# A change to a kernel

A Trainium2 kernel in raw Bass. Each change is traced through the code before it is run; then its result is given, and at the end why.

## The inputs

From the reference program:

~~~python
kernel_name = 'mk_gps_d1_gnn_r8_9501a9'
~~~

The reference program's inputs, by name, type and shape:

~~~text
x: float32 [6250, 256]
src: int32 [100000]
dst: int32 [100000]
edge_weight: float32 [100000]
L0_gnn_W: float32 [4, 256, 64]
L0_gnn_a_self: float32 [4, 64]
L0_gnn_a_neigh: float32 [4, 64]
L0_gnn_bias: float32 [4, 64]
L0_mix_w_qkv: float32 [256, 1536]
L0_mix_w_out: float32 [512, 256]
L0_mix_b_out: float32 [256]
L0_ffn_gate_w: float32 [256, 16]
L0_ffn_gate_b: float32 [16]
L0_ffn_w1: float32 [16, 256, 512]
L0_ffn_b1: float32 [16, 512]
L0_ffn_w2: float32 [16, 512, 256]
L0_ffn_b2: float32 [16, 256]
L0_ffn_gamma: float32 [256]
L0_ffn_beta: float32 [256]
~~~

## The kernel

This version passes the check below. Parts that the changes do not touch are left out, as marked.

~~~python
import math
from contextlib import ExitStack
import concourse.bass as bass
from concourse import mybir
P = 128
ALU = mybir.AluOpType
ACT = mybir.ActivationFunctionType
AX = mybir.AxisListType.X
F32 = mybir.dt.float32
I32 = mybir.dt.int32
U32 = mybir.dt.uint32
BF16 = mybir.dt.bfloat16
EPS = 1e-5
ds = bass.ds
# ... lines 15 to 37 left out
FAR = 2.0 ** 100
FAR = 2.0 ** 100
def nodes_and_sort(nc, ctx, a, m):
    N, D = a["x"].shape
    H, _, FO = a["W"].shape
    HF = H * FO
# ... lines 44 to 50 left out
    FEAT = HF + 2 * H
    X, ident = m["X"], m["ident"]
    E = a["src"].shape[0]
# ... lines 54 to 59 left out
    def sb(name, shape, dt=F32):
        return ctx.enter_context(nc.sbuf_tensor(name, shape, dt))
# ... lines 62 to 82 left out
    attn = inside(6 * width + PAIRS * P, 2, HF)
    assert PAIRS * P + 2 * HF + 512 <= 2 * width
# ... lines 85 to 89 left out
    wtmp = sb("wtmp", [P, HF])
# ... lines 91 to 102 left out
    feat_sb = sb("feat_sb", [P, 2, HF + H])
# ... lines 104 to 110 left out
    mask = inside(6 * width + PAIRS * P + 2 * HF, 512)
# ... lines 112 to 163 left out
    early, slots, at, spare = [], [[] for _ in range(NT)], 0, EARLY
# ... lines 165 to 168 left out
    for i in range(NT):
        spare = min(spare + SLOT - (STATS if i % GT == 2 and i // GT + 1 < GROUPS else 0.0), 2 * SLOT)
        while at < len(plan) and cost[plan[at][0]] <= spare:
            if plan[at][0] == "turn" and slots[i]:
                break
            slots[i].append(plan[at])
# ... lines 175 to 193 left out
    with nc.Block() as block:
        @block.sync
        def _(sp):
            sp.wait_ge(e_zero, 4)
            done = WHOLE * P
            rows, over = (E - done) // P, (E - done) % P
            for name, t in (("src", srcb), ("dst", dstb), ("ew", wgt[:, 0, :])):
                sp.dma_start(t[:, 0:WHOLE], a[name][0:done].rearrange("(p f) -> p f", f=WHOLE)).then_inc(e_in, 16)
                sp.dma_start(t[0:rows, WHOLE:WIDE], a[name][done:done + rows * P].rearrange("(p f) -> p f", f=P)).then_inc(e_in, 16)
                sp.dma_start(t[rows:rows + 1, WHOLE:WHOLE + over],
                             a[name][done + rows * P:E].rearrange("(u f) -> u f", u=1)).then_inc(e_in, 16)
# ... lines 205 to 239 left out
            def chain(ins):
                split.step(ins)
                pool.wait_ge(split.sem, split.value())
# ... lines 243 to 248 left out
        def copy_weights(act, entry):
            kind, k, arg, buf, late, without, n = entry
            if kind == "swap":
                cols = slice(0, live(k, arg >= 7))
# ... lines 253 to 256 left out
                nc.scalar.activation(wgt[:, 1 - buf, cols], wgt[:, buf, cols], ACT.Copy).then_inc(w_copied, 1)
        def weights_back(act, entry, during):
# ... lines 259 to 262 left out
            if during:
                act.wait_ge(w_turned, 2 * n["turn"] + 1)
                nc.scalar.activation(to[:, 0:512], p_s[:], ACT.Copy).then_inc(w_back, 1)
                act.wait_ge(w_turned, 2 * n["turn"] + 2)
                if arg:
                    width = live(k, True) - 512
                    nc.scalar.activation(to[:, 512:512 + width], p_s[:, 0:width], ACT.Copy).then_inc(w_back, 1)
                else:
                    ins = nc.scalar.activation(to[:, 512:WHOLE], p_s[:, 0:256], ACT.Copy)
                    if not without:
                        ins = nc.scalar.activation(to[0:LATE, WHOLE:WIDE], p_s[0:LATE, 256:384], ACT.Copy)
                    ins.then_inc(w_back, 1)
            else:
                act.wait_ge(w_turned, 2 * n["turn"] + 2)
                width = live(k, True) if arg else WHOLE
                ins = nc.scalar.activation(to[:, 0:width], p_vv[:, 0:width], ACT.Copy)
                if not arg and not without:
                    ins = nc.scalar.activation(to[0:LATE, WHOLE:WIDE], p_vv[0:LATE, WHOLE:WIDE], ACT.Copy)
                ins.then_inc(w_back, 2)
        @block.scalar
        def _(act):
            act.dma_start(wqkv[:], a["wqkv"].rearrange("(b p) n -> p b n", p=P)).then_inc(w_in, 16)
            for h in range(H):
                act.dma_start(wgat[:, :, h * FO:(h + 1) * FO],
                              a["W"][h].rearrange("(b p) o -> p b o", p=P)).then_inc(w_in, 16)
            act.dma_start(attn[:, 1, :], a["a_self"].rearrange("(u h) o -> u (h o)", u=1).to_broadcast([P, HF])).then_inc(w_in, 16)
            act.dma_start(attn[:, 0, :], a["a_neigh"].rearrange("(u h) o -> u (h o)", u=1).to_broadcast([P, HF])).then_inc(w_in, 16)
            act.dma_start(wout[:], a["w_out"].rearrange("(g p) n -> p g n", p=P)).then_inc(w_in, 16)
            act.dma_start(bout[:], a["b_out"].rearrange("(u n) -> u n", u=1)).then_inc(w_in, 16)
            def spread(g):
                t = slice(tiles_of(g)[0], tiles_of(g)[-1] + 1)
# ... lines 294 to 298 left out
            for g in range(PAIRS):
                act.wait_ge(wq_turned, g + 1)
                nc.scalar.activation(wqT[:, g, :], p_first[g % 2][:, 0:D], ACT.Copy).then_inc(wqT_copied, 1)
            def copy_t(i):
# ... lines 303 to 306 left out
                nc.scalar.activation(xnT_s[:, i % 2, :, :], p_t[:, 0:D].rearrange("p (b n) -> p b n", b=KB),
                                     ACT.Copy).then_inc(t_copied, 1)
            def stage(i):
# ... lines 310 to 312 left out
                nc.scalar.activation(table[:, i, :], p_f[:, HF + H:FEAT], ACT.Copy)
                nc.scalar.activation(feat_sb[:, i % 2, :], p_f[:, 0:HF + H], ACT.Copy).then_inc(f_staged, 1)
            def squares_of(i):
# ... lines 316 to 319 left out
                nc.scalar.activation(k_sb[:, i % KB3, :], p_k[par], ACT.Copy).then_inc(k_copied, 1)
# ... lines 321 to 324 left out
            def roots(i):
# ... lines 326 to 328 left out
                nc.scalar.activation(std[:, i % 2, :], var[:, i % 2, :], ACT.Sqrt, bias=eps[:, 0:1],
                                     scale=1.0 / 64).then_inc(std_made, 1)
            spread(0)
            copy_t(0)
            for i in range(NT):
# ... lines 334 to 336 left out
                for at, entry in enumerate(slots[i]):
# ... lines 338 to 341 left out
                if not slots[i] and i:
# ... lines 343 to 347 left out
            for g in range(PAIRS):
                act.wait_ge(t_done, g + 1)
                nc.scalar.activation(t_sb[:, g, :], p_v[g % 2][:, 0:D], ACT.Copy).then_inc(tt_copied, 1)
            act.wait_ge(g_done, 1)
            for b in range(KB):
                nc.scalar.activation(G[:, b, :], p_k[b][:, 0:D], ACT.Copy, scale=1.0 / N).then_inc(g_copied, 1)
# ... lines 354 to 357 left out
        def _(dve):
            def chain(ins):
                link.step(ins)
                dve.wait_ge(link.sem, link.value())
# ... lines 362 to 376 left out
            def weights_prepared():
                dve.wait_ge(w_in, 16 * (5 + H))
                for b in range(KB):
# ... lines 380 to 382 left out
                    chain(nc.vector.tensor_tensor(kv, kv, wmean[:].unsqueeze(2).to_broadcast([P, 2 * MH, 64]), ALU.subtract))
                for b in range(KB):
                    for s in range(2):
                        w = wgat[:, b, 0:HF]
                        chain(nc.vector.tensor_tensor(wtmp[:], w, attn[:, s, :], ALU.mult))
                        chain(nc.vector.tensor_reduce(wgat[:, b, HF + s * H:HF + (s + 1) * H],
                                                      wtmp[:].rearrange("p (h o) -> p h o", o=FO), AX, ALU.add))
                dve.sem_inc(weights_done, 1)
            def take_stats(g):
                tiles = tiles_of(g)
                t = slice(tiles[0], tiles[-1] + 1)
# ... lines 394 to 408 left out
            def invert(g):
                t = slice(tiles_of(g)[0], tiles_of(g)[-1] + 1)
# ... lines 411 to 439 left out
            def sign(entry):
                kind, k, _, buf, late, without, n = entry
                after(n)
                cols = key[:, buf, :]
                if k == 1:
                    parts = [halves(cols, 1)[0]]
                elif k < 7:
                    v = cols.rearrange("p (g b a c) -> p g b a c", b=2, a=2, c=1 << (k - 1))
                    parts = [v[:, :, 0, 1, :], v[:, :, 1, 0, :]]
                elif k == 7:
                    parts = [halves(cols, 6)[0]]
                elif k == 15:
                    parts = [cols[:, 128:384], cols[:, 640:WHOLE]]
                elif k == 16:
                    parts = [cols[:, 256:WHOLE]]
                elif k == LOG:
                    parts = [cols[:, 0:512]]
                else:
                    width = LIVE if k < 11 else WHOLE
                    v = cols[:, 0:width].rearrange("p (g b a c) -> p g b a c", b=2, a=2, c=1 << (k - 8))
                    parts = [v[:, :, 0, 1, :], v[:, :, 1, 0, :]]
                    if k == 11:
                        parts.append(cols[:, WHOLE:WHOLE + LATE // 2])
                for part in parts:
                    ins = nc.vector.tensor_scalar(part, part, -1.0, None, ALU.mult)
                if k == 7:
                    ins.then_inc(half_signed, 1)
                    dve.wait_ge(half_signed, 1)
                    ins = nc.vector.tensor_scalar(cols, cols, parity[:, 0:1], None, ALU.mult)
                ins.then_inc(signed, 1)
                dve.wait_ge(signed, n["sign"] + 1)
            def swap(entry):
# ... lines 472 to 477 left out
                if turned and bit == 9:
                    both = [(slice(0, LIVE - 512), slice(512, LIVE), slice(0, LIVE - 512))]
                    kept = slice(LIVE - 512, 512)
                elif turned and bit == 8:
                    both = [(slice(0, 256), slice(256, 512), slice(0, 256)),
                            (slice(512, 512 + LATE), slice(WHOLE, LIVE), slice(256, 256 + LATE))]
                    kept = slice(512 + LATE, WHOLE)
                else:
                    whole = WHOLE if turned and k >= 16 and bit >= 4 else width
                    both, kept = [], slice(whole, LIVE) if whole < width else None
# ... lines 488 to 504 left out
                if whole:
                    ins = nc.vector.copy_predicated(
                        paired(w2[:, 0:whole], bit),
                        mk.bitcast(U32).unsqueeze(2).to_broadcast([P, whole >> (bit + 1), 2, 1 << bit]),
# ... lines 509 to 525 left out
            def scale_v(i):
# ... lines 527 to 532 left out
                nc.vector.tensor_tensor(v_sb[:, i % KB3, :].rearrange("p (h o) -> p h o", o=64),
                                        p_v[par].rearrange("p (h o) -> p h o", o=64),
                                        rkv[:, par, :].unsqueeze(2).to_broadcast([P, MH, 64]), ALU.mult).then_inc(v_scaled, 1)
# ... lines 536 to 540 left out
            for i in range(NT):
                if i % GT == 4 and i // GT + 1 < GROUPS:
                    invert(i // GT + 1)
                for entry in slots[i][0:1]:
# ... lines 545 to 547 left out
                for entry in slots[i][1:2]:
# ... lines 549 to 551 left out
                for entry in slots[i][2:]:
# ... lines 553 to 558 left out
            for half in range(2):
                r = slice(half * 64, half * 64 + 64)
# ... lines 561 to 567 left out
        def _(pe):
# ... lines 569 to 640 left out
            def dots(i):
                pe.wait_ge(k_copied, i + 1)
                pe.wait_ge(v_scaled, i + 1)
                for g in range(PAIRS):
                    cols = slice(g * P, (g + 1) * P)
                    last = nc.tensor.matmul(p_dots[:, g, :], v_sb[:, i % KB3, cols], k_sb[:, i % KB3, cols],
# ... lines 647 to 649 left out
            for i in range(NT):
                project(i, [entry for entry in slots[i] if entry[0] == "turn"])
# ... lines 652 to 698 left out
SB = 32
HB = SB // 2
RB = 2
def edge_stream(nc, ctx, a, m):
    N = a["x"].shape[0]
    H, FO = a["a_self"].shape
    HF = H * FO
    NT = -(-N // P)
    NSB = m["NSB"]
    TURNS = NSB // RB
    RING = 4
    HS = H * SB
    GP = 8
    LANES = HB * P
    NCH = -(-a["src"].shape[0] // P)
    Q = -(-(NCH + 1) // P)
    CH, PAIRS = Q * P, m["PAIRS"]
    QJ, half, LOW = -(-PAIRS // P), PAIRS // 2, (1 << 13) - 1
    assert NT <= 1 << TILE_BITS and PACK * TILE_BITS <= 24 and QJ <= Q and NCH < CH <= 1024 and half <= 512
    assert NSB % RB == 0 and SB % RING == 0 and SB % PACK == 0 and HS == P
    acc, ident = m["acc"], m["ident"]
    pair_rel, pair_w, pair_idx = m["pair_rel"], m["pair_w"], m["pair_idx"]
    def sb(name, shape, dt=F32):
        return ctx.enter_context(nc.sbuf_tensor(name, shape, dt))
    def ps(name, shape, dt=F32):
        return ctx.enter_context(nc.psum_tensor(name, shape, dt))
    def sem(name):
        return m["sems"].enter_context(nc.semaphore(name))
    def split(t):
        return t.rearrange("p (b n) -> p b n", b=2)
    rows = m["rows_in"]
    idx = sb("idx_a", [P, 2 * RB, HB], I32)
    onehot, spread = m["onehot"], m["spread"]
    hot_t = sb("hot_t", [P, LANES], BF16)
# ... lines 733 to 739 stand in the diff
    from_first = sb("from_first", [HS, P])
    from_last = sb("from_last", [HS, P])
    max_f, max_b, top = sb("max_f", [HS, P]), sb("max_b", [HS, P]), sb("seg_top", [HS, P])
    arg = sb("arg", [HS, P])
    carry_col = sb("carry_col", [HS, 2])
    pens = sb("pens", [1, 2, H, SB + 1])
    edge_max = sb("edge_max", [1, 2 * H, SB + 1])
    run_f = sb("run_f", [1, H * (SB + 1)])
# ... lines 748 to 758 stand in the diff
    at, half_p = 4 * CH, P // 2
    srcB = big[:, at:at + CH].rearrange("p (q l) -> p q l", l=P)
    dstB = big[:, at + CH:at + 2 * CH].rearrange("p (q l) -> p q l", l=P)
    at += 2 * CH
    passes = big[:, at:at + Q * half].bitcast(BF16).rearrange("p (q n) -> p q n", q=Q)
    pick = big[:, at:at + Q * PAIRS].rearrange("p (q n) -> p q n", q=Q)
    rel = big[:, at + Q * PAIRS:at + (Q + 1) * PAIRS]
    at += (Q + 1) * PAIRS
    turned = big[:, at:at + QJ * half_p].bitcast(BF16).rearrange("p (q l) -> p q l", l=P)
    at += QJ * half_p
    word = big[0:1, at:at + PAIRS // PACK]
    assert at + PAIRS // PACK <= NT * (HF + H)
    line = onehot.rearrange("p g s l -> p (g s l)")
    iota_f, tile_f = line[:, 0:CH], line[:, CH:CH + PAIRS]
    chunk_f = hot_t[:].bitcast(F32)[:, 0:PAIRS]
    one, joined = spare_k[0:1, 0:PAIRS], spare_w[0:1, 0:PAIRS + 1]
    both = [keys[0:1, 0:PAIRS], iota_f[0:1, 0:PAIRS]]
    last = big[0:1, 4 * CH:4 * CH + PAIRS]
    place_f, step_f, step_i = sb("place_f", [P, Q]), sb("step_f", [P, Q]), sb("step_i", [P, Q], I32)
    ahead, ones_b = sb("ahead", [P, Q]), sb("ones_b", [P, P], BF16)
    zero = sb("zero_col", [P, 1])
    prep_made, passes_made, chunk_done, chunk_copied = sem("prep_made"), sem("passes_made"), sem("chunk_done"), sem("chunk_copied")
    pick_ready, codes_ready, pair_done, pair_copied = sem("pick_ready"), sem("codes_ready"), sem("pair_done"), sem("pair_copied")
    rel_ready, rel_flipped, flip_copied, last_rel_done = sem("rel_ready"), sem("rel_flipped"), sem("flip_copied"), sem("last_rel_done")
    rel_stored, links_made, zeroed = sem("rel_stored"), sem("links_made"), sem("zeroed")
    lane_made = sem("lane_made")
    idx_filled, gathered = sem("idx_filled"), [sem(f"rows{i}") for i in range(RB)]
# ... lines 786 to 789 left out
    carry_made, drop_made, col_turned, arg_made, arg_turned, ex_made = (
        sem("carry_made"), sem("drop_made"), sem("col_turned"), sem("arg_made"), sem("arg_turned"), sem("ex_made"))
    hot_made, scaled, faded, summed, added, started = (
        sem("hot_made"), sem("scaled"), sem("faded"), sem("summed"), sem("added"), sem("acc_started"))
# ... lines 794 to 804 left out
    def tiles_of(eng_type, word, count):
        _, words = nc.values_load_multi_w_load_instructions(
            m["pair_tiles"][0:1, ds(word, count)], engines=(eng_type,),
            min_val=0, max_val=(1 << (PACK * TILE_BITS)) - 1,
            skip_runtime_bounds_check_because="PACK tiles of TILE_BITS bits each")
# ... lines 810 to 816 left out
    with nc.Block() as block:
        @block.sync
        def _(sp):
            def spread_out(j):
                wait_turn(sp, hot_t_made, j)
                sp.dma_start(spread[:], m["code_d"][ds(j * LANES, LANES)].rearrange("(u l) -> u l", u=1)
                             .to_broadcast([P, LANES])).then_inc(spread_in, 16)
            def rel_out(k):
                wait_turn(sp, rel_copied, 2 * k)
                for h in range(H):
                    sp.dma_start(rel_rows[h * SB:(h + 1) * SB, :],
                                 m["code_d"][ds(k * (2 * LANES), 2 * LANES)].rearrange("(s l) -> s l", l=P)).then_inc(rel_in, 16)
            sp.wait_ge(flip_copied, 2)
# ... lines 830 to 853 left out
        def _(pool):
# ... lines 855 to 857 left out
                           allow_small_or_imprecise_dtypes=True).then_inc(prep_made, 1)
            nc.gpsimd.memset(ones_b[:], 1.0).then_inc(prep_made, 1)
            nc.gpsimd.memset(zero[:], 0.0).then_inc(prep_made, 1)
            nc.gpsimd.iota(lane[:], pattern=[[1, P]], base=0, channel_multiplier=0,
                           allow_small_or_imprecise_dtypes=True).then_inc(lane_made, 1)
            nc.gpsimd.iota(place[:], pattern=[[0, 1]], base=0, channel_multiplier=1,
                           allow_small_or_imprecise_dtypes=True).then_inc(lane_made, 1)
            with pool.Fori(0, TURNS) as turn:
                for part in range(2 * RB):
                    wait_apart(pool, idx_filled, 2 * RB * turn + (part + 1), passed)
                    b, lo = part // 2, part % 2 * HB
                    for s in range(HB):
                        nc.gpsimd.indirect_dma_start(
                            out=rows[:, b, lo + s, :], out_offset=None, in_=m["feat_d"],
                            in_offset=bass.IndirectOffsetOnAxis(idx[:, part, s:s + 1].bitcast(U32), 0)).then_inc(gathered[b], 16)
        @block.scalar
        def _(act):
            def fill(j, part):
                wait_turn(act, summed, (j - 2 * RB + 1) * HB + RING, RING + 1)
                nc.scalar.activation(idx[:, part, :], pair_idx[:, ds(j * HB, HB)], ACT.Copy).then_inc(idx_filled, 1)
            def head(k):
                act.wait_ge(rel_in, 16 * H * (k + 1))
                wait_turn(act, head_ready, k)
                nc.scalar.activation(far_rel[:], rel_rows[:], ACT.Copy, scale=FAR).then_inc(rel_copied, 1)
                act.wait_ge(rel_copied, 2 * k + 1)
                wait_turn(act, arg_made, k)
                nc.scalar.activation(from_first[:], rel_rows[:], ACT.Identity, bias=far_rel[:, 0:1],
                                     scale=-FAR).then_inc(rel_copied, 1)
# ... lines 886 to 901 stand in the diff
                act.wait_ge(chunk_done, 1)
                nc.scalar.activation(chunk_f[:, b * half:(b + 1) * half], wide[0][:, b * 512:b * 512 + half],
                                     ACT.Copy).then_inc(chunk_copied, 1)
            def take(count, out, bank):
                act.wait_ge(pair_done, count)
                nc.scalar.activation(out, bank, ACT.Copy).then_inc(pair_copied, 1)
            take(1, pair_idx[:, 0:half], wide[1][:, 0:half])
            act.wait_ge(pair_copied, 1)
            for j in range(4):
                fill(j, j)
            take(3, pair_w[:, 0:half], wide[3][:, 0:half])
            act.wait_ge(rel_flipped, 1)
            nc.scalar.activation(turned[:, 0:PAIRS // P, :], wide[2][:, 0:PAIRS // P * P].rearrange("p (q l) -> p q l", l=P),
                                 ACT.Copy).then_inc(flip_copied, 1)
            rest = PAIRS - PAIRS // P * P
            nc.scalar.activation(turned[0:rest, PAIRS // P, :], wide[2][0:rest, PAIRS // P * P:PAIRS // P * P + P],
                                 ACT.Copy).then_inc(flip_copied, 1)
            take(4, pair_w[:, half:PAIRS], wide[3][:, 512:512 + half])
            take(5, pair_idx[:, half:PAIRS], wide[1][:, 512:512 + half])
            act.wait_ge(links_made, 1)
            act.wait_ge(rel_stored, 32)
            for lo in range(0, NT, 7):
                ins = nc.scalar.activation(acc[:, lo:lo + 7, :].rearrange("p t d -> p (t d)"),
                                           zero[:, 0:1].to_broadcast([P, 7 * (HF + H)]), ACT.Copy)
            ins.then_inc(zeroed, 1)
            head(0)
            exponents(0, 0)
# ... lines 929 to 936 left out
        def _(pe):
            for _ in range(RING):
                pe.sem_inc(summed, 1)
            def look_up(k, half, tile, lookups):
                for s in lookups:
# ... lines 942 to 946 left out
                    ins = nc.tensor.matmul(p_self[:, at * 3 * H:(at + 1) * 3 * H], hot_t[:, s * P:(s + 1) * P],
                                           m["score_parts"][:, ds(tile(s), 1), :, :].rearrange("p t c h -> p (t c h)"),
# ... lines 949 to 951 left out
            def turn_z(k):
                wait_turn(pe, arg_made, k)
                wait_apart(pe, z_made, k + 1, crossed)
                nc.tensor.transpose(p_z[0:HS, 0:P], flat(z[:]), ident[:]).then_inc(z_turned, 1)
            def turn_ends(k):
                wait_apart(pe, ends_made, k + 1, crossed)
                nc.tensor.transpose(p_row[0:1, 0:HS], max_f[:, P - 1:P], ident[:])
                nc.tensor.transpose(p_row[0:1, HS:2 * HS], max_b[:, 0:1], ident[:]).then_inc(row_turned, 1)
            def turn_carry(k):
                wait_apart(pe, carry_made, k + 1, crossed)
                nc.tensor.transpose(p_row[0:HS, 256:257], flat(carry_f[:]), ident[0:1, 0:1])
                nc.tensor.transpose(p_row[0:HS, 257:258], flat(carry_b[:]), ident[0:1, 0:1]).then_inc(col_turned, 1)
            def turn_arg(k):
                pe.wait_ge(drop_made, k + 1)
                pe.wait_ge(hot_made, k * (SB // GP) + 1)
                wait_turn(pe, ex_made, 2 * k)
                nc.tensor.matmul(p_arg[:, HS:HS + H], onehot[0:1, 0, 0, :], drop[:], start=True, stop=True)
                wait_apart(pe, arg_made, k + 1, crossed)
                nc.tensor.transpose(p_arg[:, 0:HS], arg[:], ident[:]).then_inc(arg_turned, 1)
            def add_up(k, b, slots, between=None):
                for s in slots:
                    n = k * SB + s
                    if s % GP == 0:
                        pe.wait_ge(hot_made, k * (SB // GP) + (s // GP + 1))
                    pe.wait_ge(scaled, n + 1)
                    pe.wait_ge(added, n + 1)
                    nc.tensor.matmul(sums[s % RING][:, 0:HF + H], onehot[:, s // GP % 2, s % GP, :], rows[:, b, s, :],
# ... lines 979 to 1009 left out
            for q in range(Q):
                pe.wait_ge(passes_made, q + 1)
                for b in range(2):
                    ins = nc.tensor.matmul(wide[0][:, b * 512:b * 512 + half], ones_b[:], passes[:, q, b * half:(b + 1) * half],
                                           start=(q == 0), stop=(q == Q - 1))
            ins.then_inc(chunk_done, 1)
            def product(data, bank, b):
                cols = slice(b * half, (b + 1) * half)
                for q in range(Q):
                    ins = nc.tensor.matmul(bank[:, b * 512:b * 512 + half], data[:, q, :], pick[:, q, cols],
# ... lines 1020 to 1024 left out
            product(dstB, wide[1], 0).then_inc(pair_done, 1)
            pe.wait_ge(codes_ready, 2)
            product(srcB, wide[2], 0)
            pe.wait_ge(pick_ready, 2)
            product(srcB, wide[2], 1).then_inc(pair_done, 1)
            product(in_w, wide[3], 0).then_inc(pair_done, 1)
            pe.wait_ge(rel_ready, 1)
            for b in range(2):
                ins = nc.tensor.matmul(wide[0][0:1, b * 512:b * 512 + half], ident[:, P - 1:P],
                                       rel[:, b * half:(b + 1) * half], start=True, stop=True)
            ins.then_inc(last_rel_done, 1)
            for q in range(QJ):
                width = min(P, PAIRS - q * P)
                ins = nc.tensor.transpose(wide[2][0:width, q * P:(q + 1) * P], rel[:, q * P:q * P + width], ident[:])
            ins.then_inc(rel_flipped, 1)
            product(in_w, wide[3], 1).then_inc(pair_done, 1)
            product(dstB, wide[1], 1).then_inc(pair_done, 1)
            pe.wait_ge(flip_copied, 2)
            first(0)
            turn_z(0)
            pe.wait_ge(pair_copied, 4)
# ... lines 1046 to 1051 left out
        def _(dve):
            def chain(ins):
                fin.step(ins)
                dve.wait_ge(fin.sem, fin.value())
# ... lines 1056 to 1070 left out
            def picks(b):
                dve.wait_ge(chunk_copied, b + 1)
                cols = slice(b * half, (b + 1) * half)
                for q in range(Q):
                    ins = nc.vector.tensor_scalar(pick[:, q, cols], chunk_f[:, cols], place_f[:, q:q + 1], None, ALU.is_equal)
# ... lines 1076 to 1087 left out
            chain(nc.vector.tensor_copy(m["pair_tiles"][:], word))
            dve.wait_ge(pair_done, 2)
            nc.vector.scalar_tensor_tensor(out=split(rel), in0=split(tile_f), scalar=-float(P),
                                           in1=wide[2].rearrange("p (b n) -> p b n", b=2)[:, :, 0:half],
                                           op0=ALU.mult, op1=ALU.add).then_inc(rel_ready, 1)
            dve.wait_ge(rel_ready, 1)
            nc.vector.tensor_copy(pair_rel[:], rel)
            nc.vector.memset(joined, 0.0)
            for t in (m["pen_l"], m["pen_run"]):
                ins = nc.vector.memset(t[:], -FAR)
            chain(ins)
            dve.wait_ge(last_rel_done, 1)
            chain(nc.vector.tensor_copy(split(last), wide[0][0:1, :].rearrange("p (b n) -> p b n", b=2)[:, :, 0:half]))
            nc.vector.tensor_tensor(one, rel[0:1, :], last, ALU.is_equal)
            chain(nc.vector.tensor_tensor(joined[:, 1:PAIRS], rel[0:1, 1:], last[:, 0:PAIRS - 1], ALU.is_equal))
            nc.vector.tensor_tensor(both[0], one, joined[:, 0:PAIRS], ALU.mult)
            chain(nc.vector.tensor_tensor(both[1], one, joined[:, 1:PAIRS + 1], ALU.mult))
            def penalty(out, flag):
                chain(nc.vector.tensor_scalar(out, flag.rearrange("u (k s) -> u k s", s=SB), 1.0, FAR, ALU.subtract, ALU.mult))
            penalty(m["pen_l"][:, :, 0:SB], joined[:, 0:PAIRS])
            penalty(m["pen_run"][:, :, 0, 1:SB + 1], both[0])
            chain(nc.vector.tensor_scalar(m["pen_run"][:, :, 1, 1:SB], both[1].rearrange("u (k s) -> u k s", s=SB)[:, :, 0:SB - 1],
                                          1.0, FAR, ALU.subtract, ALU.mult))
            dve.sem_inc(links_made, 1)
            for _ in range(RING):
                dve.sem_inc(added, 1)
            nc.vector.memset(apart[:], -FAR).then_inc(started, 1)
            nc.vector.memset(edge_max[:], -FAR).then_inc(started, 1)
# ... lines 1116 to 1128 stand in the diff
                                      .to_broadcast([1, 2, H, SB + 1]))
                dve.wait_ge(rel_copied, 2 * k + 2)
                nc.vector.tensor_tensor(apart[:, 1:P], far_rel[:, 0:P - 1], far_rel[:, 1:P], ALU.subtract)
                nc.vector.tensor_scalar(from_last[:], far_rel[:], far_rel[:, P - 1:P], None,
                                        ALU.subtract).then_inc(head_ready, 1)
# ... lines 1134 to 1142 stand in the diff
                dve.wait_ge(head_ready, k + 1)
                nc.vector.tensor_tensor_scan(max_f[:], apart[:, 0:P], p_z[0:HS, 0:P], -FAR, ALU.add, ALU.max)
                nc.vector.tensor_tensor_scan(max_b[:, ::-1], apart[:, 1:P + 1][:, ::-1], p_z[0:HS, 0:P][:, ::-1],
                                             -FAR, ALU.add, ALU.max).then_inc(ends_made, 1)
                dve.wait_ge(ends_made, k + 1)
                chain(nc.vector.tensor_tensor(top[:], max_f[:], max_b[:], ALU.max))
            def carries(k):
                step_of = H * (SB + 1)
                before = edge_max[:, 0:H, 0]
                dve.wait_ge(row_turned, k + 1)
                chain(nc.vector.tensor_copy(edge_max[:, :, 1:SB + 1], p_row[0:1, 0:2 * HS].rearrange("p (g s) -> p g s", s=SB)))
                nc.vector.tensor_tensor_scan(run_b[:, 0:step_of][:, ::-1], flat(pens[:, 1, :, :])[:, ::-1],
                                             flat(edge_max[:, H:2 * H, :])[:, ::-1], -FAR, ALU.add, ALU.max)
                chain(nc.vector.tensor_tensor_scan(run_f[:], flat(pens[:, 0, :, :]), flat(edge_max[:, 0:H, :]),
                                                   -FAR, ALU.add, ALU.max))
                upto = run_f[:].rearrange("u (h s) -> u h s", h=H)
                after = run_b[:, 1:step_of + 1].rearrange("u (h s) -> u h s", h=H)
                nc.vector.tensor_tensor(carry_f[:], upto[:, :, 0:SB], m["pen_l"][:, ds(k, 1), 0:SB].to_broadcast([1, H, SB]), ALU.add)
                nc.vector.tensor_tensor(carry_b[:], after[:, :, 1:SB + 1], m["pen_l"][:, ds(k, 1), 1:SB + 1].to_broadcast([1, H, SB]),
                                        ALU.add).then_inc(carry_made, 1)
                chain(nc.vector.scalar_tensor_tensor(out=drop[:], in0=before, scalar=m["pen_l"][:, ds(k, 1), 0:1].rearrange("u k s -> u (k s)"),
                                                     in1=after[:, :, 0], op0=ALU.subtract, op1=ALU.subtract))
                nc.vector.tensor_scalar(drop[:], drop[:], 0.0, None, ALU.min).then_inc(drop_made, 1)
                dve.wait_ge(drop_made, k + 1)
                chain(nc.vector.tensor_copy(before, upto[:, :, SB]))
            def arguments(k):
                dve.wait_ge(col_turned, k + 1)
                chain(nc.vector.tensor_copy(carry_col[:], p_row[0:HS, 256:258]))
                chain(nc.vector.scalar_tensor_tensor(out=top[:], in0=from_first[:], scalar=carry_col[:, 0:1], in1=top[:],
                                                     op0=ALU.add, op1=ALU.max))
                chain(nc.vector.scalar_tensor_tensor(out=top[:], in0=from_last[:], scalar=carry_col[:, 1:2], in1=top[:],
                                                     op0=ALU.add, op1=ALU.max))
# ... lines 1175 to 1196 stand in the diff
                    n = k * SB + s
                    dve.wait_ge(summed, n + (RING + 1))
                    dve.wait_ge(added, n + RING)
                    of = acc[:, ds(tile(s), 1), :].rearrange("p t d -> p (t d)")
                    nc.vector.tensor_tensor(of, of, sums[s % RING][:, 0:HF + H], ALU.add).then_inc(added, 1)
            def step(k, b, turn):
                tile = tiles_of(mybir.EngineType.DVE, k * (SB // PACK), SB // PACK)
# ... lines 1204 to 1221 stand in the diff
                if more:
                    scores(k + 1, 1 - b, turn + b)
                add(k, tile, range(22, 24))
                if more:
                    local_max(k + 1)
                    select(k + 1, 0)
                add(k, tile, range(24, 26))
                if more:
                    carries(k + 1)
                add(k, tile, range(26, 27))
                if more:
                    arguments(k + 1)
                add(k, tile, range(27, SB))
                if more:
                    select(k + 1, 1)
                if there(k + 3):
                    turn_hot(2 * k + 6)
            turn_hot(0)
            turn_hot(1)
            sum_self(0)
            turn_hot(2)
            heads(0)
            scores(0, 0, 0)
            local_max(0)
            select(0, 0)
            carries(0)
            arguments(0)
# ... lines 1249 to 1252 left out
            dve.wait_ge(pair_copied, 4)
# ... lines 1254 to 1261 left out
def finish_and_route(nc, ctx, a, m):
    N, D = a["x"].shape
    H, FO = a["a_self"].shape
    HF = H * FO
    NE, _, F = a["w1"].shape
# ... lines 1267 to 1277 left out
    def sb(name, shape, dt=F32):
        return ctx.enter_context(nc.sbuf_tensor(name, shape, dt))
# ... lines 1280 to 1283 left out
    bias = sb("bias", [P, HF])
# ... lines 1285 to 1295 left out
    both = sb("r_both", [P, 2, GT, NE])
# ... lines 1297 to 1315 left out
    fill_at, fill_n = NT * (HF + H), NE * NT
# ... lines 1317 to 1328 left out
    lns, root, scaled, normed = sem("r_ln"), sem("r_root"), sem("r_scaled"), sem("normed")
# ... lines 1330 to 1340 left out
    early = [e for e in range(NE) if (NE - 1 - e) * EX >= NT * (HF + H)]
    with nc.Block() as block:
        @block.sync
        def _(sp):
            sp.dma_start(bias[:], a["bias"].rearrange("(u h) o -> u (h o)", u=1).to_broadcast([P, HF])).then_inc(bias_in, 16)
            sp.dma_start(gate_w[:], a["gate_w"].rearrange("(b p) e -> p b e", p=P)).then_inc(g_in, 16)
            sp.dma_start(gate_b[:], a["gate_b"].rearrange("(u e) -> u e", u=1).to_broadcast([P, NE])).then_inc(g_in, 16)
# ... lines 1348 to 1390 left out
        def _(act):
# ... lines 1392 to 1394 left out
            def normalise(g):
                act.wait_ge(scaled, g + 1)
                if g >= 2:
                    act.wait_ge(y_stored[g % 2], 16 * (g // 2))
                for s in range(GT):
                    t = g * GT + s
                    nc.scalar.activation(Y[:, g % 2, s, :], X[:, t, :], ACT.Identity, bias=shift[:, t:t + 1],
                                         scale=rstd[:, t:t + 1]).then_inc(normed, 1)
# ... lines 1403 to 1405 left out
            def copies(g):
                for s in range(GT):
# ... lines 1408 to 1411 left out
                    nc.scalar.activation(yT[:, t % 2, :, :], p_y[t % 2][:, 0:D].rearrange("p (b n) -> p b n", b=KB),
                                         ACT.Copy).then_inc(y_copied, 1)
            def weigh(g):
                act.wait_ge(difference, g + 1)
                nc.scalar.activation(top[:, g % 2, 1, :], top[:, g % 2, 1, :], ACT.Exp).then_inc(weight, 1)
# ... lines 1417 to 1467 left out
        def _(dve):
            def chain(ins):
                link.step(ins)
                dve.wait_ge(link.sem, link.value())
            nc.vector.memset(eps[:], EPS)
            nc.vector.memset(sofar[:, 0, 0, :], 0.0)
            chain(nc.vector.tensor_scalar(recip[:], acc[:, :, HF:HF + H], 0.5, None, ALU.max))
            chain(nc.vector.reciprocal(recip[:], recip[:]))
            dve.wait_ge(bias_in, 16)
            def finish(g):
                t = slice(g * GT, (g + 1) * GT)
                f = acc[:, t, 0:HF]
                chain(nc.vector.tensor_tensor(f.rearrange("p t (h o) -> p t h o", o=FO), f.rearrange("p t (h o) -> p t h o", o=FO),
                                              recip[:, t, :].unsqueeze(3).to_broadcast([P, GT, H, FO]), ALU.mult))
                chain(nc.vector.tensor_tensor(f, f, bias[:].unsqueeze(1).to_broadcast([P, GT, HF]), ALU.add))
# ... lines 1483 to 1498 left out
            def scales(g):
                t = slice(g * GT, (g + 1) * GT)
                dve.wait_ge(root, g + 1)
                chain(nc.vector.reciprocal(rstd[:, t], tmp[:, g % 2, 0, :]))
                nc.vector.scalar_tensor_tensor(out=shift[:, t], in0=mean[:, t], scalar=-1.0, in1=rstd[:, t],
                                               op0=ALU.mult, op1=ALU.mult).then_inc(scaled, 1)
            wide = [P, GT, NE]
            experts = iota_e[:].unsqueeze(1).to_broadcast(wide)
            def choose(g):
                dve.wait_ge(gated, (g + 1) * GT)
                nc.vector.tensor_tensor(logits[:], p_gate[g % 2][:, 0:GT * NE].rearrange("p (t e) -> p t e", e=NE),
                                        gate_b[:].unsqueeze(1).to_broadcast(wide), ALU.add).then_inc(logit_made, 1)
                dve.wait_ge(logit_made, g + 1)
                for c in range(2):
                    best = top[:, g % 2, c, :]
                    chain(nc.vector.tensor_reduce(best, logits[:], AX, ALU.max))
                    chain(nc.vector.tensor_tensor(work[:], logits[:], best.unsqueeze(2).to_broadcast(wide), ALU.not_equal))
# ... lines 1516 to 1518 left out
                    chain(nc.vector.tensor_tensor(hot[:, c, :, :], experts, first[:].unsqueeze(2).to_broadcast(wide), ALU.is_equal))
# ... lines 1520 to 1529 left out
            def put(g):
                par = g % 2
                t = slice(g * GT, (g + 1) * GT)
# ... lines 1533 to 1537 left out
                chain(nc.vector.tensor_tensor(place[:], p_place[par][:, 0:GT * NE].rearrange("p (t e) -> p t e", e=NE),
                                              base[:].unsqueeze(1).to_broadcast(wide), ALU.add))
# ... lines 1540 to 1586 left out
def experts(nc, ctx, a, m):
    N, D = a["x"].shape
    NE, _, F = a["w1"].shape
# ... lines 1590 to 1597 left out
    def sb(name, shape, dt=F32):
        return ctx.enter_context(nc.sbuf_tensor(name, shape, dt))
# ... lines 1600 to 1632 left out
    def owner(eng, slot):
        return eng.value_load(m["owner_i"][0:1, ds(slot, 1)], min_val=0, max_val=NE - 1)
    with nc.Block() as block:
        @block.sync
        def _(sp):
            def step(slot, w, turn):
                e = owner(sp, slot)
                wait_turn(sp, out_ready, slot - 1)
                sp.dma_start(b2[:, w % 2, :], a["b2"][ds(e, 1), :].to_broadcast([P, D])).then_inc(b2_in[w % 2], 16)
# ... lines 1642 to 1662 left out
        def _(act):
            def turn_over(slot, par):
                act.wait_ge(x_turned, slot + 1)
                wait_turn(act, h_done, slot - 1)
                nc.scalar.activation(xT[:, par, :, :], p_x[par][:, 0:D].rearrange("p (b n) -> p b n", b=KB),
                                     ACT.Copy).then_inc(xT_ready, 1)
            def step(slot, w, turn):
# ... lines 1670 to 1673 left out
                for f in range(FB):
                    last = nc.scalar.activation(hT[:, par, f, :], p_h[par][:, f * P:(f + 1) * P], ACT.Relu,
                                                bias=b1T[:, ds(e * FB + f, 1)])
# ... lines 1677 to 1685 left out
        def _(dve):
            def fill(slot, w):
                nc.vector.tensor_copy(idx[:, w:w + 1], m["slot_node"][:, ds(slot, 1)]).then_inc(idx_ready, 1)
            def owners(slot):
                _, es = nc.values_load_multi_w_load_instructions(
                    m["owner_i"][0:1, ds(slot, 2)], engines=(mybir.EngineType.DVE,), min_val=0, max_val=NE - 1,
                    skip_runtime_bounds_check_because="clamped to NE - 1 where the owners are made")
                return es
            def weights(slot, par, e):
                if not isinstance(slot, int) or slot > 1:
                    wait_apart(dve, h_done, slot - 1, crossed)
                mine = resident[:, ds(NE - 1 - e, 1), :].rearrange("p e n -> p (e n)")
                nc.vector.tensor_copy(w1[:, par, :], mine[:, 0:KB * F]).then_inc(w1_ready, 1)
            def second(slot, e):
                if not isinstance(slot, int) or slot > 0:
                    wait_apart(dve, o_done, slot, crossed)
                nc.vector.tensor_copy(w2[:], resident[:, ds(NE - 1 - e, 1), KB * F:EX].rearrange("p e n -> p (e n)")).then_inc(w2_ready, 1)
            def step(slot, w, turn):
# ... lines 1704 to 1714 left out
                nc.vector.tensor_copy(to[:, w:w + 1], m["slot_pair"][:, ds(slot, 1)])
# ... lines 1716 to 1727 left out
        def _(pe):
# ... lines 1729 to 1738 left out
            def up(slot, w, turn):
# ... lines 1740 to 1743 left out
                for f in range(FB):
                    cols = slice(f * P, (f + 1) * P)
                    for b in range(KB):
                        last = nc.tensor.matmul(p_h[par][:, cols], w1[:, par, b * F + f * P:b * F + (f + 1) * P], xT[:, par, b, :],
# ... lines 1748 to 1768 left out
def combine(nc, ctx, a, m):
# ... lines 1770 to 1786 left out
    def sb(name, shape, dt=F32):
        return ctx.enter_context(nc.sbuf_tensor(name, shape, dt))
# ... lines 1789 to 1796 left out
    y_made, summed_c, var_made, rooted, scaled, normed, res_made = (
# ... lines 1798 to 1800 left out
    with nc.Block() as block:
        @block.sync
        def _(sp):
            sp.dma_start(gamma[:], a["gamma"].rearrange("(u d) -> u d", u=1).to_broadcast([P, D])).then_inc(gamma_in, 16)
            sp.dma_start(beta[:], a["beta"].rearrange("(u d) -> u d", u=1).to_broadcast([P, D])).then_inc(beta_in, 16)
# ... lines 1806 to 1823 left out
        def _(pool):
            pool.wait_ge(beta_in, 16)
            for g in range(GROUPS):
                t = slice(g * GT, (g + 1) * GT)
                pool.wait_ge(y_made, g + 1)
                nc.gpsimd.tensor_tensor(X[:, t, :], X[:, t, :], beta[:].unsqueeze(1).to_broadcast([P, GT, D]), ALU.add).then_inc(shifted, 1)
        @block.scalar
        def _(act):
            def inputs(g):
                if g >= YB:
                    act.wait_ge(res_made, g - YB + 1)
                for s in range(GT):
                    t = g * GT + s
                    ins = nc.scalar.activation(Y[:, g % YB, s, :], X[:, t, :], ACT.Identity, bias=m["y_shift"][:, t:t + 1],
                                               scale=m["y_rstd"][:, t:t + 1])
                ins.then_inc(y_made, 1)
            def roots(g):
                t = slice(g * GT, (g + 1) * GT)
                act.wait_ge(var_made, g + 1)
                nc.scalar.activation(tmp[:, 0, t], tmp[:, 1, t], ACT.Sqrt, bias=eps[:, 0:1]).then_inc(rooted, 1)
            def normalise(g):
                act.wait_ge(scaled, g + 1)
                for s in range(GT):
                    t = g * GT + s
                    ins = nc.scalar.activation(Y[:, g % YB, s, :], total(g, s), ACT.Identity, bias=shift[:, t:t + 1],
                                               scale=rstd[:, t:t + 1])
# ... lines 1850 to 1870 left out
        def _(dve):
            def chain(ins):
                link.step(ins)
                dve.wait_ge(link.sem, link.value())
# ... lines 1875 to 1883 left out
            def statistics(g):
# ... lines 1885 to 1888 left out
                t = slice(g * GT, (g + 1) * GT)
# ... lines 1890 to 1898 left out
            def scales(g):
                t = slice(g * GT, (g + 1) * GT)
                dve.wait_ge(rooted, g + 1)
                chain(nc.vector.reciprocal(rstd[:, t], tmp[:, 0, t]))
                nc.vector.tensor_tensor(shift[:, t], mean[:, t], rstd[:, t], ALU.mult).then_inc(scaled, 1)
            def finish(g):
                t = slice(g * GT, (g + 1) * GT)
                dve.wait_ge(normed, g + 1)
                chain(nc.vector.tensor_tensor(Y[:, g % YB, :, :], Y[:, g % YB, :, :], gamma[:].unsqueeze(1).to_broadcast([P, GT, D]), ALU.mult))
# ... lines 1908 to 1921 left out
def gps_layer(nc, a, out):
    N, D = a["x"].shape
    H, FO = a["a_self"].shape
    NE = a["w1"].shape[0]
# ... lines 1926 to 1929 left out
    slots = (2 * NT * P + NE * (P - 1)) // P
    m = {"PAIRS": -(-pairs // (RB * SB)) * RB * SB, "SLOTS": slots + -slots % 4, "out": out}
    for name, rows, width in (("feat_d", NT * P, H * FO + H), ("y_d", NT * P, D), ("moe_d", (2 * NT + P + m["SLOTS"]) * P, D)):
        m[name] = nc.dram_tensor(name, [rows, width], F32).ap()
# ... lines 1934 to 1938 left out
    with ExitStack() as sems, ExitStack() as kept:
# ... lines 1940 to 1947 left out
        with ExitStack() as graph:
            keep(graph, "pair_rel", [P, m["PAIRS"]], BF16)
            keep(graph, "pair_idx", [P, m["PAIRS"]], I32)
            keep(graph, "pair_w", [P, m["PAIRS"]])
# ... lines 1952 to 1960 left out
            width = H * FO + H
# ... lines 1962 to 1968 left out
            m["onehot"] = carve(2 * 8 * P).rearrange("p (g s l) -> p g s l", s=8, l=P)
# ... lines 1970 to 2003 left out
~~~

## The check

Each version is built for the chip and then run in the instruction-level simulator with its race detector on. The run must end, and the outputs must be finite and agree with the reference within bounds. A version can fail by a data race, a semaphore race, a deadlock, NaN or inf, wrong values, a read of memory that it has not written, or a refusal by the build. The simulator fills memory that was never written with NaN and refuses most reads of bytes that still belong to an earlier tile. The race detector takes semaphore waits and drains, with what follows from them, as order. Queue order serves between TensorE's matmuls and transposes, except in the row-tile case below; on another engine it does not order a compute instruction's write after an earlier compute instruction's read, whatever the distance. It also counts as data races, when nothing orders them, two engines on one PSUM bank and 32-partition quadrant, reads included; two matmuls from different row tiles of one tiling mode into one bank and quadrant; and two Pool instructions in which different Q7 cores both read or both write the same 16 partitions, the cores being counted from each operand's start partition. A wait on an engine's compute instruction covers its earlier compute instructions. Most reads of SBUF or PSUM bytes last written under another tensor's name are refused, padding included.

## Change 1, to the kernel above

~~~diff
--- before.py
+++ after.py
@@ -733,7 +733,6 @@
     lane = sb("lane", [P, P])
     place = sb("lane_col", [P, 1])
     rel_rows = sb("rel_rows", [HS, P], BF16)
-    z_self = sb("z_self", [P, H, SB])
     z = sb("z", [P, H, SB])
     far_rel = sb("far_rel", [HS, P])
     apart = sb("apart", [HS, P + 1])
@@ -748,11 +747,13 @@
     run_b = sb("run_b", [1, H * (SB + 1) + 1])
     carry_f, carry_b = sb("carry_f", [1, H, SB]), sb("carry_b", [1, H, SB])
     drop = sb("drop", [1, H])
-    fade = sb("fade", [P, H])
     wide = [ps(f"wide{i}", [P, 1024]) for i in range(4)]
     sums = [wide[i // 2][:, i % 2 * 512:i % 2 * 512 + 512] for i in range(RING)]
     p_self, p_z = wide[2][:, 0:SB * 3 * H], wide[2][:, 512:1024]
-    p_row, p_arg = wide[3][:, 0:512], wide[3][:, 512:1024]
+    p_row, p_arg = p_z[:, P:512], wide[3][:, 512:1024]
+    lane_p = wide[3][:, 0:P]
+    z_p = wide[3][:, P:P + HS].rearrange("p (h s) -> p h s", h=H)
+    fade_p = p_arg[:, 2 * HS:2 * HS + H]
     big, into = m["big"], m["sorted_in"]
     keys, weights = m["key"][:, into, :], m["wgt"][:, into, :]
     spare_k, spare_w = m["key"][:, 1 - into, :], m["wgt"][:, 1 - into, :]
@@ -886,16 +887,28 @@
             def exponents(k, b):
                 act.wait_ge(arg_turned, k + 1)
                 wait_turn(act, faded, k)
-                nc.scalar.activation(fade[:], p_arg[:, HS:HS + H], ACT.Exp).then_inc(ex_made, 1)
+                nc.scalar.activation(fade_p, p_arg[:, HS:HS + H], ACT.Exp).then_inc(ex_made, 1)
                 nc.scalar.activation(rows[:, b, :, HF:HF + H].rearrange("p s h -> p h s"),
                                      p_arg[:, 0:HS].rearrange("p (h s) -> p h s", s=SB), ACT.Exp).then_inc(ex_made, 1)
+            def scale(k, b, slots):
+                for s in slots:
+                    for h in range(H):
+                        cols = slice(h * FO, (h + 1) * FO)
+                        ins = nc.scalar.activation(rows[:, b, s, cols], rows[:, b, s, cols], ACT.Copy,
+                                                   scale=rows[:, b, s, HF + h:HF + h + 1])
+                    ins.then_inc(scaled, 1)
             def step(k, b, turn):
+                act.wait_ge(ex_made, 2 * k + 2)
+                scale(k, b, range(0, 6))
                 if there(k + 1) and not (isinstance(k, int) and k == 0):
                     fill(2 * k + 3, (2 * b + 3) % (2 * RB))
+                scale(k, b, range(6, 12))
                 if there(k + 1):
                     head(k + 1)
+                scale(k, b, range(12, 24))
                 if there(k + 2):
                     fill(2 * k + 4, 2 * b)
+                scale(k, b, range(24, SB))
                 if there(k + 1):
                     exponents(k + 1, 1 - b)
             for b in range(2):
@@ -1116,13 +1129,15 @@
             nc.vector.memset(run_b[:], -FAR).then_inc(started, 1)
             dve.wait_ge(started, 3)
             dve.wait_ge(lane_made, 2)
+            dve.wait_ge(pair_copied, 4)
+            chain(nc.vector.tensor_copy(lane_p, lane[:]))
             def turn_hot(j):
                 dve.wait_ge(spread_in, 16 * (j + 1))
                 wait_turn(dve, half_looked, j)
                 nc.vector.tensor_scalar(hot_t[:], spread[:], place[:, 0:1], None, ALU.is_equal).then_inc(hot_t_made, 1)
             def sum_self(k):
                 dve.wait_ge(half_looked, 2 * k + 2)
-                nc.vector.tensor_reduce(z_self[:].rearrange("p h s -> p s h"),
+                nc.vector.tensor_reduce(z_p.rearrange("p h s -> p s h"),
                                         p_self.rearrange("p (s c h) -> p s h c", c=3, h=H), AX, ALU.add).then_inc(self_summed, 1)
             def heads(k):
                 nc.vector.tensor_copy(pens[:], m["pen_run"][:, ds(k, 1), :, :].rearrange("u k d s -> u (k d) s").unsqueeze(2)
@@ -1134,9 +1149,9 @@
             def scores(k, b, turn):
                 dve.wait_ge(gathered[b], (turn + 1) * (SB * 16))
                 dve.wait_ge(self_summed, k + 1)
-                chain(nc.vector.tensor_tensor(z[:], z_self[:], rows[:, b, :, HF:HF + H].rearrange("p s h -> p h s"), ALU.add))
-                chain(nc.vector.scalar_tensor_tensor(out=z[:], in0=z[:], scalar=0.2, in1=z[:], op0=ALU.mult, op1=ALU.max))
-                nc.vector.tensor_tensor(z[:], z[:], pair_w[:, ds(k * SB, SB)].unsqueeze(1).to_broadcast([P, H, SB]),
+                chain(nc.vector.tensor_tensor(z[:], z_p, rows[:, b, :, HF:HF + H].rearrange("p s h -> p h s"), ALU.add))
+                chain(nc.vector.scalar_tensor_tensor(out=z_p, in0=z[:], scalar=0.2, in1=z[:], op0=ALU.mult, op1=ALU.max))
+                nc.vector.tensor_tensor(z[:], z_p, pair_w[:, ds(k * SB, SB)].unsqueeze(1).to_broadcast([P, H, SB]),
                                         ALU.mult).then_inc(z_made, 1)
             def local_max(k):
                 dve.wait_ge(z_turned, k + 1)
@@ -1175,22 +1190,16 @@
                 nc.vector.tensor_tensor(arg[:], p_z[0:HS, 0:P], top[:], ALU.subtract).then_inc(arg_made, 1)
             def select(k, g):
                 wait_turn(dve, summed, k * SB + (g - 1) * GP + RING, RING + 1)
-                nc.vector.tensor_tensor(onehot[:, g % 2, :, :], lane[:].unsqueeze(1).to_broadcast([P, GP, P]),
+                nc.vector.tensor_tensor(onehot[:, g % 2, :, :], lane_p.unsqueeze(1).to_broadcast([P, GP, P]),
                                         pair_rel[:, ds(k * SB + g * GP, GP)].unsqueeze(2).to_broadcast([P, GP, P]),
                                         ALU.is_equal).then_inc(hot_made, 1)
-            def scale(k, b, g):
+            def fade_row(k, tile):
                 dve.wait_ge(ex_made, 2 * k + 2)
-                group = rows[:, b, g * GP:(g + 1) * GP, :]
-                feat = group[:, :, 0:HF].rearrange("p s (h o) -> p s h o", o=FO)
-                nc.vector.tensor_tensor(feat, feat, group[:, :, HF:HF + H].unsqueeze(3).to_broadcast([P, GP, H, FO]),
-                                        ALU.mult).then_inc(scaled, GP)
-            def fade_row(k, tile):
-                dve.wait_ge(ex_made, 2 * k + 1)
                 dve.wait_ge(added, k * SB + RING)
                 of = acc[:, ds(tile(0), 1), :].rearrange("p t d -> p (t d)")
                 nc.vector.tensor_tensor(of[:, 0:HF].rearrange("p (h o) -> p h o", o=FO), of[:, 0:HF].rearrange("p (h o) -> p h o", o=FO),
-                                        fade[:].unsqueeze(2).to_broadcast([P, H, FO]), ALU.mult)
-                nc.vector.tensor_tensor(of[:, HF:HF + H], of[:, HF:HF + H], fade[:], ALU.mult).then_inc(faded, 1)
+                                        fade_p.unsqueeze(2).to_broadcast([P, H, FO]), ALU.mult)
+                nc.vector.tensor_tensor(of[:, HF:HF + H], of[:, HF:HF + H], fade_p, ALU.mult).then_inc(faded, 1)
                 dve.wait_ge(faded, k + 1)
             def add(k, tile, slots):
                 for s in slots:
@@ -1204,18 +1213,14 @@
                 more, later = there(k + 1), there(k + 2)
                 if more:
                     sum_self(k + 1)
-                scale(k, b, 0)
                 fade_row(k, tile)
-                scale(k, b, 1)
                 add(k, tile, range(0, 8))
                 select(k, 2)
-                scale(k, b, 2)
                 add(k, tile, range(8, 11))
                 if later:
                     turn_hot(2 * k + 5)
                 add(k, tile, range(11, 16))
                 select(k, 3)
-                scale(k, b, 3)
                 if more:
                     heads(k + 1)
                 add(k, tile, range(16, 22))
~~~

### Trace

Step 1, hunks in order.
- 1: drops SBUF `z_self`.
- 2: drops `fade`. `p_row` moves from bank 6 into bank 5 (`p_z[:, P:512]`). `lane_p` (cols 0-127) and `z_p` (128-255) go in `wide[3]`, bank 6; `fade_p` goes in bank 7.
- 3: on ScalarE, `exponents` writes `fade_p`; new `scale(k, b, slots)` increments `scaled` by 1 per slot; four calls in `step`.
- 4: VectorE waits `pair_copied` 4 and copies `lane` to `lane_p`; `sum_self` writes `z_p`.
- 5: `scores` alternates `z` and `z_p`.
- 6: `select` reads `lane_p`; VectorE `scale` goes; `fade_row` reads `fade_p` and waits `ex_made` 2k+2.
- 7: removes the VectorE `scale` calls.

Step 2, geometry. `HS == P` and SB=32 give H=4, HS=128. Each `wide[i]` is 1024 fp32, two banks. `p_row` has 384 columns; its highest use is 257, which is column 385 of bank 5, clear of `p_z[0:HS, 0:P]`. `z_p` ends at column 255 of bank 6. `fade_p` is columns 256-259 of bank 7; `p_arg` uses 0-131 there. No overlap in bytes.

Step 3, the early wait. Can `dve.wait_ge(pair_copied, 4)` stall for ever? The four increments are take(1), take(3), take(4), take(5). take(5) needs the fifth `pair_done`. TensorE's printed waits before it are `passes_made`, `codes_ready`, `pick_ready` and `rel_ready`. `rel_ready` is printed earlier on VectorE; lines 1076 to 1087, where other increments stand, also precede the new wait. ScalarE needs `rel_flipped`, after `rel_ready`. The first four fills want `summed` at no more than (3-3)*16+4 = 4, which TensorE's RING increments supply. No need reaches past the new wait. It also puts the copy after ScalarE's last read of bank 6, in take(3), and after TensorE's products there.

Step 4, bank 6 in the loop. Printed users are now `lane_p` reads in `select` and `z_p` in `sum_self` and `scores`, all VectorE; no printed TensorE or ScalarE access remains, since `p_row` has left. `lane_p` is written by `chain(nc.vector.tensor_copy(lane_p, lane[:]))` after `lane_made` 2, before the first select. Lines 979 to 1009 are left out and could only matter if they named this bank.

Step 5, `z_p` hazards on one engine. Trip k: reduce writes `z_p` (`self_summed` waited), add reads it (chained), `scalar_tensor_tensor` writes it (chained), multiply reads it and increments `z_made`. Could `sum_self(k+1)` overwrite under that last read? `local_max(k)` waits `z_turned` k+1, which TensorE raises only after `z_made` k+1. For k=0, `local_max(0)` precedes step 0's `sum_self(1)`; in a middle trip `local_max(k+1)` precedes the next step likewise. Ordered by semaphores. `z` itself: the multiply rewrites it after the chained reader, and the next add comes after `z_turned`.

Step 6, operands. Each new VectorE instruction has at most one PSUM tensor input: `z_p` with `rows`, `z` twice from SBUF, `z_p` with `pair_w`, `lane_p` with `pair_rel`, `acc` with `fade_p`. The Trainium skill's PSUM page names two PSUM inputs as the failing case and wants 4-byte writes; all writes here are fp32. ScalarE may read and write PSUM, so `exponents` is legal.

Step 7, bank 5 now shared by two uses. Could TensorE write `p_row` while VectorE reads `p_z`?
- `turn_ends(k)` waits `ends_made`, raised by the second scan, the last `p_z` read of `local_max`.
- VectorE then works in other banks until `row_turned`, and `carries` copies `p_row` under a chain before `carry_made`.
- `turn_carry(k)` waits `carry_made`. VectorE touches only SBUF until `col_turned`, apart from adds on banks 0-3.
- `arguments` reads `p_row[.., 256:258]` and lastly `p_z`, raising `arg_made`.
- `turn_z(k+1)` waits `arg_made` and `z_made` of k+1, which follows on VectorE.
So writer and reader alternate strictly. The transposes clear written bits, not data, so `p_z` survives until `arg`. At the start `flip_copied` 2 clears the ScalarE reads of `wide[2]`, and `rel_ready` the VectorE read. Row tiles all start at partition 0.

Step 8, bank 7 with three engines. Trip k: TensorE `turn_arg(k)` ends in `arg_turned`; ScalarE `exponents(k)` waits it, reads `p_arg`, writes `fade_p`, reads `p_arg` again; VectorE `fade_row` waits `ex_made` 2k+2, so both ScalarE instructions are finished. The old 2k+1 would have met the second read. Next, can `turn_arg(k+1)` write while `fade_row(k)` reads? It waits `drop_made` k+2, raised in `carries(k+1)`, which VectorE issues after `dve.wait_ge(faded, k + 1)`. `exponents(k+1)` also waits `faded` through `wait_turn(act, faded, k)`. The three engines take turns, and matmul flags do not alter the bytes of `fade_p`.

Step 9, ScalarE `scale`. Its inputs: gathered rows, ordered through `gathered[b]` in `scores`, `z_made`, the TensorE turns and `arg_turned`; exponents, by `act.wait_ge(ex_made, 2 * k + 2)`. The four head columns are disjoint, and in place. `scaled` rises by one on the last head: slot 0 of trip 0 gives 1, slot 31 gives 32, trip k ends at 32k+32, as 4 times 8 did. TensorE's `scaled` n+1 therefore covers the whole slot. `ACT.Copy` with a per-partition `scale`: the Trainium skill's ScalarE page allows scale as a [128,1] pointer operand with the same instruction; the builder's own check of Copy is not shown, a small residue.

Step 10, deadlock with the longer ScalarE queue. Step k:
- slots 0-5, then `fill(2k+3)` needs `summed` 32k+4, all of step k-1. That step's slots were scaled before.
- slots 6-11, then `head(k+1)` needs `rel_in`, `arg_made` k+1 and `head_ready` k+1, from the earlier trip.
- slots 12-23, then `fill(2k+4)` needs `summed` 32k+20, slots 0-15. Those are scaled; VectorE must add up to slot 11, ahead of `heads(k+1)`, which needs only the `head(k+1)` already issued.
- slots 24-31, then `exponents(k+1)` needs `arguments(k+1)`, after add 26 on VectorE.
`scores(k+1)` needs gathers from `fill(2k+2)` in the preceding step and `fill(2k+3)`, both earlier. No cycle. In the last trip the conditional calls drop out and all 32 slots are still scaled. The TensorE loop order is unseen but unchanged.

Step 11, buffer reuse. `fill(2k+4)` lets the gather overwrite `rows[b]` slots 0-15 only after those matmuls, which follow their scaling; ScalarE's later slots 24-31 lie in the other half. The `fill(2k+3)` target is `1-b`, not being scaled. Removed VectorE `scale` carried only the `ex_made` wait, now in `fade_row`.

Step 12, weighing. No fault is found. The riskiest new access is `fade_p` in bank 7, read by VectorE between ScalarE and TensorE accesses; `dve.wait_ge(ex_made, 2 * k + 2)` closes it on one side and `drop_made` on the other. Remaining doubt lies in unseen TensorE lines and the builder's view of Copy with a pointer scale. The forecast is a pass.

Verdict before the run: it passes the check (chance of passing: 84 in 100).

### Result

The version passed the check.

## Why change 1 passed

A near version failed with a data race:

~~~text
PsumBankConflict: PSUM bank conflict (core 0): PE WRITE(wide2) and the earlier DVE READ(wide2) both use PSUM bank 4, partitions 0-31, and nothing orders them: the earlier instruction is DVE instruction #1147 and engine PE is only synchronized with DVE instructions through #1146.
Prior Instruction I-9186 : DVE TensorTensor out=[dt.float32@big_set+30404:[[32768, 128], [1, 1024]]] in=[dt.float32@wide2_set+384:[[1024, 128], [0, 8], [1, 128]], dt.bfloat16@pair_rel_set+8:[[832, 128], [1, 8], [0, 128]]] op=AluOpType.is_equal  update:S[hot_made]++1
[cut]
~~~

From that version to this one:

~~~diff
--- before.py
+++ after.py
@@ -751,7 +751,7 @@
     sums = [wide[i // 2][:, i % 2 * 512:i % 2 * 512 + 512] for i in range(RING)]
     p_self, p_z = wide[2][:, 0:SB * 3 * H], wide[2][:, 512:1024]
-    p_row, p_arg = wide[3][:, 0:512], wide[3][:, 512:1024]
-    lane_p = wide[2][:, 384:384 + P]
-    z_p = p_z[:, P:P + HS].rearrange("p (h s) -> p h s", h=H)
+    p_row, p_arg = p_z[:, P:512], wide[3][:, 512:1024]
+    lane_p = wide[3][:, 0:P]
+    z_p = wide[3][:, P:P + HS].rearrange("p (h s) -> p h s", h=H)
     fade_p = p_arg[:, 2 * HS:2 * HS + H]
     big, into = m["big"], m["sorted_in"]
@@ -1130,5 +1130,5 @@
             dve.wait_ge(started, 3)
             dve.wait_ge(lane_made, 2)
-            dve.wait_ge(flip_copied, 2)
+            dve.wait_ge(pair_copied, 4)
             chain(nc.vector.tensor_copy(lane_p, lane[:]))
             def turn_hot(j):
@@ -1195,5 +1195,5 @@
                                         ALU.is_equal).then_inc(hot_made, 1)
             def fade_row(k, tile):
-                dve.wait_ge(ex_made, 2 * k + 1)
+                dve.wait_ge(ex_made, 2 * k + 2)
                 dve.wait_ge(added, k * SB + RING)
                 of = acc[:, ds(tile(0), 1), :].rearrange("p t d -> p (t d)")
~~~

The riskiest choice is which PSUM bank holds the lane numbers that every `select` reads. In the kernel before the change `select` reads `lane[:]` from SBUF, so no bank is involved.

The near version set `lane_p = wide[2][:, 384:384 + P]`, in bank 4 with `p_self`. Its message names a DVE read at `wide2_set+384`, which is `lane_p` in `select`, against a PE write of `wide2` in bank 4. That write is likely a `look_up` matmul into `p_self`; the message does not print it. That DVE read is what PE had not waited for: PE was synchronized through #1146, and the read is #1147. Disjoint columns do not help. By the message and the PSUM skill page, what counts is bank and 32-partition quadrant.

This version puts `lane_p` and `z_p` in bank 6, as `wide[3][:, 0:P]` and the 128 columns after it, and moves `p_row` to bank 5. In the printed loop only VectorE then uses bank 6.

Earlier, TensorE writes `product(in_w, wide[3], 0)` there and ScalarE reads it in `take(3, ...)`. `dve.wait_ge(pair_copied, 4)` puts the first `lane_p` write after both. Bank 6 with the older `flip_copied` wait was not run.

`p_row` shares bank 5 safely because `z_turned`, `ends_made`, `row_turned`, `carry_made`, `col_turned` and `arg_made` make TensorE and VectorE alternate.

On a chip. No chip run of this version is shown, and a pass in the simulator leaves that open.

The trace in hindsight. The forecast was right. Step 4 decided it: after `p_row` leaves, VectorE alone uses bank 6 in the printed loop, and step 3 shows that `pair_copied` 4 clears the setup uses without a stall. Step 7 closes the bank that `p_row` entered.

Recounted: column 385 for `p_row`, `summed` 32k+4 and 32k+20, slot 11 for the add, and 32k+32 for `scaled` all hold.

Step 4 leaned on left-out lines 979 to 1009, and step 10 on an unseen TensorE order. Step 10 also passes over `turn_hot(2 * k + 5)`, which stands before the add of slot 11 and has waits of its own. The pass settles these in the simulator, along with step 9's doubt about Copy with a pointer scale.

To carry over. When an operand moves from SBUF into spare PSUM columns, list every engine that touches that bank and quadrant, whatever the columns. Choose a bank whose other users are ordered by waits, and check the setup uses of that bank as well as the loop.
